# A change to a kernel

A Trainium2 kernel in raw Bass. Each change is traced through the code before it is run; then its result is given, and at the end why.

## The inputs

The reference program's inputs, by name, type and shape:

~~~text
x: float32 [625, 1024]
src: int32 [10625]
dst: int32 [10625]
edge_type_8: int32 [10625]
edge_weight: float32 [10625]
L0_gnn_W: float32 [1024, 1024]
L0_mix_Wq: float32 [1024, 1024]
L0_mix_Wk: float32 [1024, 1024]
L0_mix_Wv: float32 [1024, 1024]
L0_mix_proj: float32 [1024, 256]
L0_ffn_router_w: float32 [1024, 16]
L0_ffn_router_b: float32 [16]
L0_ffn_w_gate: float32 [16, 1024, 1408]
L0_ffn_w_up: float32 [16, 1024, 1408]
L0_ffn_w_down: float32 [16, 1408, 1024]
L0_ffn_sw_gate: float32 [1024, 1408]
L0_ffn_sw_up: float32 [1024, 1408]
L0_ffn_sw_down: float32 [1408, 1024]
L1_gnn_weight: float32 [8, 1024, 1024]
L1_gnn_root: float32 [1024, 1024]
L1_gnn_bias: float32 [1024]
L1_gnn_w_gate: float32 [2048, 1024]
L1_gnn_b_gate: float32 [1024]
L1_mix_Wqkv: float32 [1024, 3072]
L1_mix_bqkv: float32 [3072]
L1_mix_Wout: float32 [1024, 1024]
L1_mix_bout: float32 [1024]
L1_mix_omega: float32 [64, 256]
L1_ffn_w_router: float32 [1024, 8]
L1_ffn_w1: float32 [8, 1024, 64]
L1_ffn_w3: float32 [8, 1024, 64]
L1_ffn_w2: float32 [8, 64, 1024]
L1_ffn_ws1: float32 [1024, 64]
L1_ffn_ws3: float32 [1024, 64]
L1_ffn_ws2: float32 [64, 1024]
~~~

## The kernel

This version passes the check below. Parts that the changes do not touch are left out, as marked.

~~~python
import concourse.bass as bass
from concourse import mybir
ALU = mybir.AluOpType
ACT = mybir.ActivationFunctionType
F32 = mybir.dt.float32
F32R = mybir.dt.float32r
BF16 = mybir.dt.bfloat16
I32 = mybir.dt.int32
U32 = mybir.dt.uint32
U16 = mybir.dt.uint16
AX = mybir.AxisListType.X
N, D, T, TP = 625, 1024, 5, 125
NT, H = 628, 314
KD = D // 128
EC = 85
NCH, NBK = 123, 40
NG, GC = 32, 3
NW = NG * GC
E0, C0, F0 = 16, 98, 1408
FB = F0 // 128
# ... lines 21 to 24 left out
class Sig:
    def __init__(self, nc, name, step=1):
        self.name, self.sem, self.step, self.n, self.at = name, nc.alloc_semaphore(name), step, 0, {}
    def up(self, *keys):
        self.n += self.step
        for k in keys:
            self.at[k] = self.n
        return self.sem, self.step
# ... lines 33 to 42 left out
        self.e, self.counting, self.had = e, counting, {}
    def wait_ge(self, sig, *key):
        v = sig.n if not key else sig.at.get(key[0], 0) if self.counting else sig.at[key[0]]
        if v > self.had.get(sig.name, 0):
            self.e.wait_ge(sig.sem, v)
            self.had[sig.name] = v
class Banks:
    def __init__(self, nc):
        self.ps = nc.alloc_psum_tensor("ps", [128, 8, 512], F32)
# ... lines 52 to 54 left out
        self.next, self.held, self.group, self.need, self.outs = 0, set(), {}, {}, {}
        self.last = [None] * 8
# ... lines 57 to 65 left out
        got, at = [], self.next
# ... lines 67 to 80 left out
        self.group[key] = got
        return got
    def before(self, key, i=None):
        return self.need[key][i] if i is not None else [x for y in self.need[key] for x in y]
    def out(self, key, i=0, tag=None):
        self.outs.setdefault((key, i), []).append(tag)
        return self.emptied[self.group[key][i]].sem, 1
    def done(self, key, i=0, tag=None):
        return self.emptied[self.group[key][i]], (key, i, tag)
    def empty(self, key, i=0):
        return self.emptied[self.group[key][i]], ("all", key, i)
    def one(self, b, rows=128, a=0, n=512):
        return self.ps[0:rows, b, a:a + n]
# ... lines 94 to 102 left out
class Weights:
# ... lines 104 to 108 left out
    def place(self, raws, rings):
        for r in range(3):
            mine = [c for c in self.all if c.region == r]
            was, held, slot, i = {}, {}, 0, 0
# ... lines 113 to 126 left out
    def due(self, key, done):
        i = self.of[key]
        r = self.all[i].region
        end = min(i + len(self.rings[r]), len(self.all))
# ... lines 131 to 135 left out
        self.nc, self.base, self.size = nc, (nc.sbuf_base + 31) // 32 * 32, size
        nc.alloc_sbuf_tensor("slab", [128, size // 4], F32)
    def at(self, name, off, n, dt=F32):
        assert off % 32 == 0 and off + n * (2 if dt in (BF16, U16) else 4) <= self.size, (name, off, n)
        return self.nc.alloc_sbuf_tensor_at(name, [128, n], dt, offset=self.base + off)[:, :]
# ... lines 141 to 148 left out
def tt(e, out, x, y, op):
    return e.tensor_tensor(out, x, y, op)
def ts(e, out, x, s1, s2, op0, op1=None):
    return e.tensor_scalar(out, x, s1, s2, op0) if op1 is None else e.tensor_scalar(out, x, s1, s2, op0, op1)
def stt(e, out, x, s, y, op0, op1):
    return e.scalar_tensor_tensor(out=out, in0=x, scalar=s, in1=y, op0=op0, op1=op1)
# ... lines 155 to 162 left out
class Program:
# ... lines 164 to 173 left out
        self.ps = Banks(nc)
# ... lines 175 to 182 left out
        self.ident, self.iota = m["cst"][:, 0:128], m["cst"][:, 128:128 + NT]
# ... lines 184 to 186 left out
    def memory(self, nc):
# ... lines 188 to 197 left out
        def at(name, off, n, dt=F32):
            m[name] = M.at(name, off, n, dt)
# ... lines 200 to 202 left out
        R1, R2, R3, U, W = self.oR1, self.oR2, self.oR3, self.oU, self.oW
# ... lines 204 to 221 left out
        pair("proj", U, 2048)
        pair("xk", R3, 2048)
        pair("g", R3, 2048)
        pair("gq", U, 2048)
        pair("kv0", R3, 2048)
        pair("kf", R3 + 16384, 1280)
        pair("qf", R3 + 26624, 1256)
        at("hx0", R3 + 36672, 320)
        at("hx1", R3 + 37952, 320)
        at("Aw", R2, T * NT)
        pair("A", R3 + 15168, 3140)
        pair("aw", R2 + 12576, 3140)
        for i in range(5):
            at(f"od{i}", U + i * 2528, NT, F32R)
        for i in range(12):
            at(f"lc{i}", U + 16736 + i * 512 if i < 7 else R2 + 37696 + (i - 7) * 512, 128, F32R)
        for i in range(4):
            for j, n in enumerate(("lh", "ll")):
# ... lines 240 to 251 stand in the diff
            at(f"bod{i}", R3 + 30336 + i * 1280, NT, BF16)
        for i in range(4):
            at(f"blc{i}", R3 + 39296 + i * 256, 128, BF16)
# ... lines 255 to 266 left out
        for i in range(2):
            at(f"eo{i}", U + i * 4096, 1024)
        pair("hid", U + 8192, 2 * NT)
        for i in range(7):
            at(f"yg{i}", R3 + i * 4096, 1024)
        for i, n in enumerate(("zk", "zq")):
            pair(n, U + i * 10048, 2 * NT)
# ... lines 274 to 368 left out
    def s(self, name):
        if name not in self.sigs:
            self.sigs[name] = Sig(self.nc, name)
        return self.sigs[name]
# ... lines 373 to 377 left out
    def weights(self):
        a, m = self.a, self.m
        W = self.W = Weights(m)
# ... lines 381 to 524 left out
    def sync(self, e):
# ... lines 526 to 528 left out
        for i, n in enumerate(("src", "dst", "edge_type_8")):
            e.dma_start(m["ei"][0:TP, i * EC:(i + 1) * EC], a[n].rearrange("(p c) -> p c", p=TP)).then_inc(*self.landed(n).up(0))
# ... lines 531 to 592 left out
    def Tt(self, k, t, name="T"):
        s = slice(k * NT + t * TP, k * NT + (t + 1) * TP)
        return self.m[name + "_h"][:, s], self.m[name + "_l"][:, s]
    def t_pair(self, q, key):
        b, = self.ps.take(key, 1, 2)
        for emptied in self.ps.before(key):
            q.wait_ge(*emptied)
        return self.ps.halves(b)
    def t_trn(self, q, key, name="T", slot=None):
        outs = self.t_pair(q, key)
        if slot is not None:
# ... lines 604 to 606 left out
        for k in range(KD):
            c = slice(k * 128, (k + 1) * 128)
            ins = mm3(q.e, outs, (hi[:, c], lo[:, c]), self.Tk(k, name), k == 0, k == KD - 1)
            if k == KD - 1:
                ins.then_inc(*self.s("product").up(key))
# ... lines 612 to 618 stand in the diff
            self.ps.held, self.ps.next = set(range(8)) - set(was), was[0]
        bs = self.ps.take(group, T)
        if slot is not None:
# ... lines 622 to 627 stand in the diff
                if ready:
                    q.wait_ge(*ready(k))
                for t in range(T):
                    if k == 0:
                        for emptied in self.ps.before(group, t):
                            q.wait_ge(*emptied)
                    c = slice(j * 512, (j + 1) * 512)
                    ins = mm3(q.e, [self.ps.one(bs[t], TP)], lhs(k, t), [(hi[:, c], lo[:, c])], k == 0, k == nk - 1)
                    if k == nk - 1:
                        ins.then_inc(*self.s("product").up((*group, "t", t), key))
                    elif t == T - 1 and j == min(2, nk - 2 * i) - 1:
                        ins.then_inc(*self.s("product").up(key))
                    if slot is not None:
                        self.t_tally(q, slot + k * T + t)
        self.ps.held = set()
    def v_add_x1(self, q, group, h, t):
# ... lines 644 to 646 left out
        tt(q.e, self.x[:, c], self.ps.one(self.ps.group[group][t], TP), self.x[:, c], ALU.add).then_inc(*self.ps.out(group, t))
    def v_add_x(self, q, group, h, stats=None):
# ... lines 649 to 670 left out
        e, m, ps = q.e, self.m, self.ps
# ... lines 672 to 682 left out
    def t_count(self, q, name, nb, scan):
        e, m, ps = q.e, self.m, self.ps
        tot = scan[0:TP, EC - 1:nb * EC:EC]
        b, = ps.take(("counts", name), 1)
        for emptied in ps.before(("counts", name)):
            q.wait_ge(*emptied)
        q.wait_ge(self.s("sorted"), (name, "scan"))
        mm(e, ps.one(b, TP, 0, nb), m["trib"][0:TP, 0:TP], tot, True, True)
        mm(e, ps.one(b, TP, 64, nb), m["oneb"][0:TP, 0:TP], tot, True, True).then_inc(*self.s("sort_sums").up(name))
    def t_chunk_ends(self, q):
        e, m, ps = q.e, self.m, self.ps
        b, = ps.take("chunks", 1)
        for emptied in ps.before("chunks"):
            q.wait_ge(*emptied)
        q.wait_ge(self.landed("cst"), 0)
        q.wait_ge(self.s("sorted"), "chunk ends")
        mm(e, ps.one(b, 128, 0, NCH + 1), m["ones"][0:NCH, :], m["dg"][0:NCH, :], True, True).then_inc(*self.s("sort_sums").up("chunks"))
# ... lines 700 to 704 left out
    def v_keep(self, q, n, name):
        for i in range(4):
            c = slice(i * 512, (i + 1) * 512)
# ... lines 708 to 718 stand in the diff
        self.a_norms(q, 0)
    def v_features(self, q):
        e, m, S = q.e, self.m, self.s("sorted")
        srcf, dstf, typf, w_, bk, blk = (m[n][0:TP, :] for n in ("srcf", "dstf", "typf", "w", "bk", "blk"))
        e.memset(m["none"], -1.0).then_inc(*S.up("none"))
        e.memset(m["ones"].bitcast(F32), 1.0).then_inc(*S.up("ones"))
        e.memset(m["oneb"], 1.0).then_inc(*S.up("oneb"))
        e.memset(m["zrow"], 0.0).then_inc(*self.s("row_of_zeros").up(0))
        q.wait_ge(self.landed("src"), 0)
        e.tensor_copy(srcf, m["ei"][0:TP, 0:EC]).then_inc(*S.up("srcf"))
        q.wait_ge(self.landed("dst"), 0)
        e.tensor_copy(dstf, m["ei"][0:TP, EC:2 * EC]).then_inc(*S.up("dstf"))
        q.wait_ge(self.landed("edge_type_8"), 0)
        e.tensor_copy(typf, m["ei"][0:TP, 2 * EC:]).then_inc(*S.up("typf"))
        q.wait_ge(S, "srcf")
        ts(e, blk, srcf, float(TP), None, ALU.is_ge).then_inc(*S.up())
        for j in range(2, T):
            q.wait_ge(S)
            stt(e, blk, srcf, float(TP * j), blk, ALU.is_ge, ALU.add).then_inc(*S.up("blk"))
        dat = m["dat"][0:TP, :].rearrange("p (c f) -> p c f", f=4)
        q.wait_ge(S)
        stt(e, dat[:, :, 0], blk, -float(TP), srcf, ALU.mult, ALU.add)
        e.tensor_copy(dat[:, :, 1], dstf)
        q.wait_ge(self.landed("edge_weight"), 0)
# ... lines 743 to 788 stand in the diff
        e.tensor_copy(nch, n32).then_inc(*S.up())
        q.wait_ge(S)
        e.tensor_tensor_scan(end, one, nch, 0.0, ALU.mult, ALU.add).then_inc(*S.up())
        q.wait_ge(S)
        tt(e, nch, end, nch, ALU.subtract).then_inc(*S.up())
# ... lines 794 to 803 stand in the diff
        st = m[st][0:TP, 0:(b - a) * EC].rearrange("p (b c) -> p b c", b=b - a)
        q.wait_ge(S)
# ... lines 806 to 813 stand in the diff
        q.wait_ge(S)
        ts(e, idx, pos, 1.0 / 128, 1.0 / 256 - 0.5, ALU.mult, ALU.add).then_inc(*S.up())
        q.wait_ge(S)
        e.tensor_copy(tmp, idx).then_inc(*S.up())
        q.wait_ge(S)
        stt(e, pos, tmp, -128.0, pos, ALU.mult, ALU.add).then_inc(*S.up())
        q.wait_ge(S)
        stt(e, pos, pos, float(nch), tmp, ALU.mult, ALU.add).then_inc(*S.up())
        q.wait_ge(S)
        e.tensor_copy(idx, pos).then_inc(*S.up(key))
    def v_sort(self, q, step):
# ... lines 825 to 850 stand in the diff
            q.wait_ge(S)
# ... lines 852 to 865 stand in the diff
        e.dma_start(self.d_edges.rearrange("(p c) f -> p (c f)", p=128), m["none"]).then_inc(*self.landed("no_edges").up(1))
        for o in range(KD):
            self.p_low(q, ("Wk", o))
        q.wait_ge(self.s("sorted"), "widx")
        q.wait_ge(self.s("sorted"), "dat")
        q.wait_ge(self.landed("no_edges"), 1)
        for c in range(EC):
            to = bass.IndirectOffsetOnAxis(ap=m["widx"][0:TP, c:c + 1].bitcast(U32), axis=0)
            e.indirect_dma_start(self.d_wedges, to, m["dat"][0:TP, 4 * c:4 * c + 4], None).then_inc(*self.landed("weighted_edges").up(c))
        q.wait_ge(self.landed("weighted_edges"), EC - 1)
        e.dma_start(m["se"], wedges).then_inc(*self.landed("sorted_edges").up(0))
    def p_scatter(self, q, part):
        q.wait_ge(self.s("sorted"), "idx")
        for c in range(part * 10, min(part * 10 + 10, EC)):
            to = bass.IndirectOffsetOnAxis(ap=self.m["idx"][0:TP, c:c + 1].bitcast(U32), axis=0)
# ... lines 881 to 892 left out
        e, ps = q.e, self.ps
# ... lines 894 to 903 left out
    def a_deviation(self, q, L):
        q.wait_ge(self.s("deviation"), (L, "var"))
        q.e.activation(self.m["r1"][0:TP, :], self.m["r0"][0:TP, :], ACT.Sqrt).then_inc(*self.s("root").up(L))
# ... lines 907 to 915 left out
        e, m, ps = q.e, self.m, self.ps
# ... lines 917 to 927 left out
    def v_layernorm(self, q, L):
        e, m, ps = q.e, self.m, self.ps
        buf, keep = self.layernorm_of(L)
        S = self.s("deviation")
        x = rows(self.x, T)
        mv = m["mv"][0:TP, :].rearrange("p (t s) -> p t s", t=T)
        r0, r1, r2, rs = (m[n][0:TP, :] for n in ("r0", "r1", "r2", "nrm"))
        for t in range(T):
            q.wait_ge(self.s("stats"), self.stats_at)
            e.bn_aggr(mv[:, t, :], m["st"][0:TP, t * 12:(t + 1) * 12]).then_inc(*S.up())
        q.wait_ge(S)
        ts(e, r0, m["mv"][0:TP, 1:2 * T:2], EPS, None, ALU.add).then_inc(*S.up((L, "var")))
        q.wait_ge(self.s("root"), L)
        e.reciprocal(r2, r1).then_inc(*S.up())
        q.wait_ge(S)
        tt(e, r1, r2, r2, ALU.mult).then_inc(*S.up())
        q.wait_ge(S)
        tt(e, r1, r1, r0, ALU.mult).then_inc(*S.up())
        q.wait_ge(S)
        ts(e, r1, r1, -0.5, 1.5, ALU.mult, ALU.add).then_inc(*S.up())
        q.wait_ge(S)
        tt(e, rs, r2, r1, ALU.mult).then_inc(*S.up())
# ... lines 950 to 955 left out
        def norm(t):
# ... lines 957 to 964 left out
            ts(e, buf[t], x[:, t, :], m["mv"][0:TP, 2 * t:2 * t + 1], rs[:, t:t + 1], ALU.subtract, ALU.mult).then_inc(*self.s("normalized").up((L, t)))
# ... lines 966 to 988 left out
        m, ps = self.m, self.ps
# ... lines 990 to 1000 left out
    def t_mix0(self, q):
        e, m, ps = q.e, self.m, self.ps
        S = self.s("mix0_sums")
        q.wait_ge(*ps.done("Wk", 3, "low"))
        for t in range(T):
            b, = ps.take(("kf", t), 1)
            for emptied in ps.before(("kf", t)):
# ... lines 1008 to 1010 left out
            for k in range(KD):
                R = [(m["g_h"][:, k * 256:(k + 1) * 256], m["g_l"][:, k * 256:(k + 1) * 256])]
                ins = mm3(e, [ps.one(b, TP, 0, 256)], self.Tt(k, t), R, k == 0, k == KD - 1)
# ... lines 1014 to 1019 left out
        for k in range(KD):
            b, = ps.take(("xk", k), 1)
            for emptied in ps.before(("xk", k)):
# ... lines 1023 to 1029 left out
        for c in range(2):
            outs = self.t_pair(q, ("qf", c))
            for k in range(KD):
# ... lines 1033 to 1039 stand in the diff
            q.wait_ge(*emptied)
        for k in range(KD):
            hi, lo = self.t_chunk(q, ("WvT", k))
# ... lines 1043 to 1049 left out
        for emptied in ps.before("zs"):
            q.wait_ge(*emptied)
        q.wait_ge(self.s("sorted"), "ones")
        q.wait_ge(self.s("elu_low"), ("qf", 1, 1))
        for t in range(T):
            for c in range(2):
                L = self.Tt(c, t, "qf")
# ... lines 1057 to 1062 stand in the diff
            for t in range(T):
                for emptied in ps.before(("num", h), t):
                    q.wait_ge(*emptied)
                for c in range(2):
                    w = slice(c * 1024 + h * 512, c * 1024 + (h + 1) * 512)
                    ins = mm3(e, [ps.one(bs[t], TP)], self.Tt(c, t, "qf"), [(m["kv0_h"][:, w], m["kv0_l"][:, w])], c == 0, c == 1)
                ins.then_inc(*S.up(("num", h, t)))
    def a_elu(self, q, piece):
        e, ps = q.e, self.ps
        group, h, _, x0, x1, hi, _ = piece
# ... lines 1073 to 1079 left out
    def a_mix0(self, q):
        e, m, ps = q.e, self.m, self.ps
# ... lines 1082 to 1087 left out
        for k in range(KD):
            q.wait_ge(self.s("mix0_sums"), ("xk", k))
# ... lines 1090 to 1092 left out
        for h in range(2):
            for i in range(4):
                self.a_high(q, ("W0", h, i))
            for t in range(T):
                q.wait_ge(self.s("product"), ("W0", h, "t", t))
                e.activation(self.spread(h, t)[0], ps.one(ps.group["W0", h][t], TP), ACT.Copy).then_inc(*ps.out(("W0", h), t, "high"))
# ... lines 1099 to 1103 left out
        q.wait_ge(self.s("row_of_zeros"), 0)
        e.dma_start(self.ei[0:E0 * C0, :].rearrange("(p r) (c d) -> p (r c) d", p=112, d=128),
                    m["zrow"][0:112, :].unsqueeze(1).to_broadcast([112, 112, 128])).then_inc(*self.landed("no_tokens").up(0))
# ... lines 1107 to 1113 left out
    def v_elu(self, q, piece):
        e, ps = q.e, self.ps
        group, h, src, x0, x1, hi, lo = piece
# ... lines 1117 to 1123 left out
        q.wait_ge(self.s("mix0_sums"), group)
        ts(e, x0, src(), 0.0, None, ALU.min).then_inc(*self.s("elu_min").up(key))
        q.wait_ge(self.s("elu_exp"), key)
        stt(e, x1, src(), 0.0, x1, ALU.max, ALU.add).then_inc(*ps.out(group, 0, h))
# ... lines 1128 to 1130 left out
    def v_mix0(self, q):
        e, m, ps = q.e, self.m, self.ps
# ... lines 1133 to 1141 left out
            lo_of(e, m["xk_l"][:, c], ps.one(ps.group["xk", k][0], 128, 0, 256), m["xk_h"][:, c]).then_inc(*ps.out(("xk", k), 0, "low"))
        for piece in pieces[T:]:
            self.v_elu(q, piece)
# ... lines 1145 to 1159 stand in the diff
            lo_of(e, m["kv0_l"][:, c], ps.one(ps.group["kv"][i]), m["kv0_h"][:, c]).then_inc(*ps.out("kv", i, "low"))
        nrm = m["nrm"][0:TP, :]
        q.wait_ge(self.s("mix0_sums"), "zs")
# ... lines 1163 to 1168 stand in the diff
        q.wait_ge(self.s("edge_weights"), "high")
        lo_of(e, m["sw_l"], se[:, :, 2], m["sw_h"]).then_inc(*self.s("edge_weights").up("low"))
        for c in range(5):
            self.v_targets(q, c)
        for h in range(2):
            for t in range(T):
                c = slice(t * D + h * 512, t * D + (h + 1) * 512)
                q.wait_ge(self.s("mix0_sums"), ("num", h, t))
                q.wait_ge(self.s("over_sum"), 0)
                stt(e, self.x[:, c], ps.one(ps.group["num", h][t], TP), nrm[:, t:t + 1], self.x[:, c], ALU.mult, ALU.add).then_inc(*ps.out(("num", h), t))
        self.xd = ps.done(("num", 1), T - 1)
    def t_adjacency(self, q):
        e, m, ps = q.e, self.m, self.ps
        for g in range(NG):
            outs = self.t_pair(q, ("weight", g))
            for c in range(g * GC, (g + 1) * GC):
                od = m[f"od{c % 5}"]
                q.wait_ge(self.s("targets"), c)
                for j, n in enumerate(("lh", "ll")):
                    q.wait_ge(self.s("sources_weighted"), (("high", "low")[j], c))
                    for h in range(2):
                        ins = mm(e, outs[h][0:TP], m[f"{n}{c % 4}"][:, 0:TP], od[:, h * H:(h + 1) * H], c == g * GC and j == 0, c == g * GC + GC - 1 and j == 1)
                ins.then_inc(*self.s("chunk").up(c))
    def a_adjacency(self, q):
        e, m, ps = q.e, self.m, self.ps
        for c in range(NW):
            lc, lh, ll = m[f"lc{c % 12}"], m[f"lh{c % 4}"], m[f"ll{c % 4}"]
            q.wait_ge(self.s("sources"), c)
            q.wait_ge(self.s("edge_weights"), "low")
            if c < 4:
                q.wait_ge(self.s("mix0_sums"), ("qf", 1))
            else:
                q.wait_ge(self.s("chunk"), c - 4)
            e.activation(lh, lc.bitcast(F32), ACT.Copy, scale=m["sw_h"][:, c:c + 1].bitcast(F32)).then_inc(*self.s("sources_weighted").up(("high", c)))
            e.activation(ll, lc.bitcast(F32), ACT.Copy, scale=m["sw_l"][:, c:c + 1].bitcast(F32)).then_inc(*self.s("sources_weighted").up(("low", c)))
    def v_targets(self, q, c):
        if c < 5:
            q.wait_ge(self.s("mix0_sums"), ("qf", 1))
        else:
            q.wait_ge(self.s("chunk"), c - 5)
        ts(q.e, self.m[f"od{c % 5}"], self.iota, self.m["se"][:, 4 * c + 1:4 * c + 2], None, ALU.is_equal).then_inc(*self.s("targets").up(c))
    def v_adjacency(self, q):
        e, m, ps, regs = q.e, self.m, self.ps, self.regs
        for g in range(NG):
            for c in range(g * GC + 5, min(g * GC + 8, NW)):
                self.v_targets(q, c)
            if g % 8 == 0:
                q.wait_ge(self.s("sorted"), "off")
                e.reg_load(regs, m["off"][0:1, g:g + 8])
            q.wait_ge(self.s("chunk"), g * GC + GC - 1)
            if g:
                q.wait_ge(*ps.done(("weight", g - 1)))
            else:
                q.wait_ge(self.s("zeros"), "Aw")
            v = e.snap(regs[g % 8], min_val=0, max_val=(T - 1) * NT)
            o = two(m["Aw"][0:TP, bass.ds(v, NT)])
            tt(e, o, ps.two(ps.group["weight", g][0], slice(0, TP)), o, ALU.add).then_inc(*ps.out(("weight", g)))
    def p_adjacency(self, q):
        e, m = q.e, self.m
        se = m["se"].rearrange("p (c f) -> p c f", f=4)
        q.wait_ge(self.landed("sorted_edges"), 0)
        q.wait_ge(self.s("mix0_sums"), ("qf", 1))
        for c in range(NW):
            if c > 11:
                q.wait_ge(self.s("sources_weighted"), ("low", c - 12))
            elif c > 6:
                q.wait_ge(self.s("product"), ("W0", 1, 3))
            e.tensor_scalar(m[f"lc{c % 12}"], self.iota[:, 0:128], se[:, c, 0:1], None, ALU.is_equal).then_inc(*self.s("sources").up(c))
    def by_targets(self, n, t):
        return self.m[n][0:TP, :].rearrange("p (s n) -> p s n", s=T)[:, :, t * TP:(t + 1) * TP]
    def t_spread(self, q):
        e, m, ps = q.e, self.m, self.ps
        for t in range(T):
            bs = ps.take(("agg", t), 2)
            for emptied in ps.before(("agg", t)):
# ... lines 1244 to 1249 left out
    def a_spread(self, q):
        e, m = q.e, self.m
        for t in range(T):
            q.wait_ge(*self.ps.done(("weight", NG - 1)))
            e.activation(self.by_targets("aw_h", t), self.by_targets("Aw", t), ACT.Copy).then_inc(*self.s("A_high").up(t))
        self.a_high(q, ("om", 0))
    def v_spread(self, q):
        e, m, ps = q.e, self.m, self.ps
        for t in range(T):
            q.wait_ge(self.s("A_high"), t)
            lo_of(e, self.by_targets("aw_l", t), self.by_targets("Aw", t), self.by_targets("aw_h", t)).then_inc(*self.s("A_low").up(t))
        for t in range(T):
            for h in range(2):
# ... lines 1263 to 1265 left out
                tt(e, self.x[:, c], ps.one(ps.group["agg", t][h], TP), self.x[:, c], ALU.add).then_inc(*ps.out(("agg", t), h))
# ... lines 1267 to 1271 left out
        e, m, ps = q.e, self.m, self.ps
# ... lines 1273 to 1301 left out
    def a_route(self, q, R, step):
# ... lines 1303 to 1305 left out
        if step == 2:
            ne = (16, 8)[R]
            q.wait_ge(self.s("routed"), (R, "shifted"))
            q.e.activation(m["pr"][0:TP, 0:T * ne], m["lg"][0:TP, 0:T * ne], ACT.Exp).then_inc(*self.s("exp_logits").up(R))
# ... lines 1310 to 1315 left out
    def v_route(self, q, R, step):
        e, m, ps, S = q.e, self.m, self.ps, self.s("routed")
        ne = (16, 8)[R]
        lg, pr = (m[n][0:TP, 0:T * ne].rearrange("p (t e) -> p t e", t=T) for n in ("lg", "pr"))
# ... lines 1320 to 1329 left out
        if step == 1:
            q.wait_ge(self.s("turned_logits"), R)
            for t in range(T):
                src = ps.one(ps.group["logits", R][t // 4], TP, (t % 4) * 128, ne)
                e.tensor_copy(lg[:, t, :], src).then_inc(*ps.out(("logits", R), t // 4))
        if step == 2:
            q.wait_ge(*ps.done(("logits", R), 1))
            q.wait_ge(*ps.done(("logits", R), 0))
            e.tensor_reduce(m5, lg, AX, ALU.max).then_inc(*S.up())
            q.wait_ge(S)
            tt(e, lg, lg, wide(m5), ALU.subtract).then_inc(*S.up((R, "shifted")))
        if step == 3:
            q.wait_ge(self.s("exp_logits"), R)
            e.tensor_reduce(m5, pr, AX, ALU.add).then_inc(*S.up())
# ... lines 1344 to 1346 left out
            tt(e, pr, pr, wide(m5), ALU.mult).then_inc(*S.up())
            q.wait_ge(S)
            for t in range(T):
                e.max(v8[:, t, :], pr[:, t, :]).then_inc(*S.up())
            q.wait_ge(S)
            for t in range(T):
                e.max_index(i8[:, t, :], v8[:, t, :], pr[:, t, :]).then_inc(*S.up())
        if step == 4:
# ... lines 1355 to 1358 left out
            for k, n in enumerate(("o1", "o2")):
                o = m[n][0:TP, 0:T * ne].rearrange("p (t e) -> p t e", t=T)
                tt(e, o, iot, i8f[:, :, k:k + 1].to_broadcast([TP, T, ne]), ALU.is_equal).then_inc(*S.up((R, "best")))
# ... lines 1362 to 1369 left out
    def v_chosen(self, q):
        e, m, S = q.e, self.m, self.s("routed")
# ... lines 1372 to 1374 left out
        e.tensor_reduce(m5, v8[:, :, 0:2], AX, ALU.add).then_inc(*S.up())
        q.wait_ge(S)
        ts(e, m5, m5, 1e-9, None, ALU.add).then_inc(*S.up())
# ... lines 1378 to 1380 left out
        tt(e, v2, v8[:, :, 0:2], m5.unsqueeze(2).to_broadcast([TP, T, 2]), ALU.mult).then_inc(*S.up())
        tt(e, m["cb"][0:TP, :], m["o1"][0:TP, :], m["o2"][0:TP, :], ALU.add).then_inc(*S.up((0, "chosen")))
    def v_places(self, q, step):
        e, m, ps, S = q.e, self.m, self.ps, self.s("routed")
        pf, wi, sd, sg, sdp = (m[n][0:TP, :] for n in ("pos", "wi", "sd", "sg_", "sdp"))
        r3 = lambda z: z.rearrange("p (t k) -> p t k", t=T)
        if step == 6:
            q1, pos = m["q1"][0:TP, :], r3(pf)
            q.wait_ge(self.s("place_sums"), 0)
            for k, n in enumerate(("o1", "o2")):
                q.wait_ge(S)
                tt(e, q1, ps.one(ps.group["places"][0], TP, 0, 80), m[n][0:TP, :], ALU.mult).then_inc(*ps.out("places", 0, k))
                q.wait_ge(*ps.done("places", 0, k))
                e.tensor_reduce(pos[:, :, k], q1.rearrange("p (t e) -> p t e", t=T), AX, ALU.add).then_inc(*S.up())
        if step == 7:
# ... lines 1396 to 1399 left out
            ts(e, sdp, self.iota[0:TP, 0:2 * T], float(TP), m["bcol"][0:TP, 33:34], ALU.mult, ALU.add).then_inc(*S.up())
            q.wait_ge(S)
            ts(e, sdp, sdp, float(E0 * C0), None, ALU.add).then_inc(*S.up())
            q.wait_ge(S)
            tt(e, sd, sg, sdp, ALU.subtract).then_inc(*S.up())
            q.wait_ge(S)
            tt(e, sd, sd, wi, ALU.mult).then_inc(*S.up())
            q.wait_ge(S)
            tt(e, sd, sd, sdp, ALU.add).then_inc(*S.up())
            q.wait_ge(S)
            e.tensor_copy(m["sdi"][0:TP, :], sd).then_inc(*S.up("to"))
            ts(e, pf, pf, float(C0 - 1), None, ALU.min).then_inc(*S.up())
            q.wait_ge(S)
            stt(e, r3(sg), i8k, float(C0), r3(pf), ALU.mult, ALU.add).then_inc(*S.up())
            q.wait_ge(S)
            e.tensor_copy(m["sgi"][0:TP, :], sg).then_inc(*S.up("from"))
            tt(e, m["vs"][0:TP, :], m["vs"][0:TP, :], wi, ALU.mult).then_inc(*S.up("share"))
        if step > 7:
# ... lines 1418 to 1421 left out
            tt(e, self.x[:, c], self.x[:, c], m["xn"][0:TP, c], ALU.add).then_inc(*self.s("x_plus_xn").up(t))
# ... lines 1423 to 1436 left out
        e, m, ps = q.e, self.m, self.ps
# ... lines 1438 to 1453 left out
    def v_unit(self, q, i):
        e, m, ps = q.e, self.m, self.ps
# ... lines 1456 to 1458 left out
        elif kind == "up":
# ... lines 1460 to 1465 left out
            tt(e, two(m["hf"]), ps.two(ps.group["swu", z][0]), two(m["sg"]), ALU.mult).then_inc(*ps.out(("swu", z)))
# ... lines 1467 to 1469 left out
        else:
            self.v_low(q, ("swd", f0, z, 0))
            last = f0 + 2 >= FB
            self.v_add_x(q, ("swd", f0, z), z, 2 if last and z else None)
            if last and not z:
# ... lines 1475 to 1477 left out
    def t_experts(self, q):
        e, m, ps = q.e, self.m, self.ps
        q.wait_ge(*self.T_ready(1))
        self.t_route(q, 0, 0)
        for i in range(11):
            if i > 3:
                self.t_route(q, 0, i + 1)
# ... lines 1485 to 1496 stand in the diff
            self.t_up(q, "wg", x)
            if x:
# ... lines 1499 to 1511 left out
    def t_enter(self, q, x):
        ps, xin = self.ps, self.m["xin"]
        bs = ps.take(("enter", x), 2)
        for emptied in ps.before(("enter", x)):
# ... lines 1516 to 1521 left out
        ps = self.ps
# ... lines 1523 to 1534 left out
        ps = self.ps
# ... lines 1536 to 1544 left out
        ps = self.ps
# ... lines 1546 to 1557 left out
        e, m, ps = q.e, self.m, self.ps
# ... lines 1559 to 1603 left out
    def a_entered(self, q, x, j):
        hi, _, src = self.entered(x, j)
        q.wait_ge(self.s("turned_tokens"), x)
        if x > 1:
# ... lines 1608 to 1614 stand in the diff
        q.wait_ge(*self.ps.done(("enter", x), j, "high"))
        lo_of(q.e, lo, src, hi).then_inc(*self.ps.out(("enter", x), j, "low"))
    def turned(self, x, j):
# ... lines 1618 to 1640 left out
    def v_experts(self, q):
        e, m, ps = q.e, self.m, self.ps
        self.v_route(q, 0, 0)
        for i in range(11):
            if i > 3:
                self.v_route(q, 0, i + 1)
# ... lines 1647 to 1658 stand in the diff
        for x in range(E0 + 1):
            if x < E0:
                for k in range(KD):
# ... lines 1662 to 1688 left out
    def v_product(self, q, x, i):
        m, ps = self.m, self.ps
# ... lines 1691 to 1695 left out
        tt(q.e, m["eh"][0:C0, a:b], ps.one(ps.group["wu", x][i], C0, 0, b - a), m["eg"][0:C0, a:b], ALU.mult).then_inc(*ps.out(("wu", x), i))
    def v_combine(self, q, t):
        m = self.m
        c = slice(t * D, (t + 1) * D)
        for k in range(2):
# ... lines 1701 to 1704 left out
            stt(q.e, self.x[:, c], m[f"yg{i % 7}"][0:TP, :], m["vs"][0:TP, i:i + 1], self.x[:, c], ALU.mult, ALU.add).then_inc(*self.s("combined").up(i))
# ... lines 1706 to 1734 left out
    def blocks(self):
        keys = [("Wout", h, i) for h in range(2) for i in range(4)] + [("root", o) for o in range(KD)]
        n = 0
        for b, key in enumerate(keys):
            size = 10 if b < 8 else 8
# ... lines 1740 to 1742 left out
        ps = self.ps
# ... lines 1744 to 1747 left out
        m, ps = self.m, self.ps
# ... lines 1749 to 1763 left out
    def a_signs(self, q, chunks):
        m = self.m
        for c in chunks:
# ... lines 1767 to 1769 left out
            q.e.activation(m[f"bod{c % 8}"], self.iota, ACT.Sign, bias=m["bias"][:, c:c + 1]).then_inc(*self.s("chunk_signs").up(c))
    def v_tally(self, q, c):
        m, ps = self.m, self.ps
# ... lines 1773 to 1786 left out
    def v_slots(self, q):
        e, m, S = q.e, self.m, self.s("slots")
        bkr, nxt = m["bkr"][:, 0:NCH], m["bkr"][:, 1:NCH + 1]
        same, slot = m["same"], m["bslot"]
        q.wait_ge(self.s("feature_low"), ("q", 7, 1))
        e.memset(same[:, 0:1], 0.0).then_inc(*S.up())
        tt(e, same[:, 1:NCH + 1], bkr, nxt, ALU.is_equal).then_inc(*S.up())
        stt(e, slot, self.iota[:, 0:NCH], float(NBK + 1), bkr, ALU.add, ALU.subtract).then_inc(*S.up())
        q.wait_ge(S)
        tt(e, slot, slot, same[:, 1:NCH + 1], ALU.mult).then_inc(*S.up())
        q.wait_ge(S)
        tt(e, slot, slot, bkr, ALU.add).then_inc(*S.up())
        q.wait_ge(S)
        ts(e, m["brows"], slot, 128.0, None, ALU.mult).then_inc(*S.up("rows"))
        q.wait_ge(self.landed("chunks_again"), 0)
        ts(e, m["bias"], m["seb"].rearrange("p (c f) -> p c f", f=4)[:, :, 1], -1.0, -0.5, ALU.mult, ALU.add).then_inc(*self.s("chunk_bias").up(0))
    def p_tallies(self, q):
# ... lines 1804 to 1806 left out
        q.wait_ge(self.landed("edges"), EC - 1)
        e.dma_start(m["seb"], self.d_edges.rearrange("(p c) f -> p (c f)", p=128)).then_inc(*self.landed("chunks_again").up(0))
        q.wait_ge(self.landed("chunks_again"), 0)
        for c in range(NCH):
# ... lines 1811 to 1815 left out
            e.tensor_scalar(m[f"blc{c % 5}"], self.iota[:, 0:128], seb[:, c, 0:1], None, ALU.is_equal).then_inc(*self.s("chunk_sources").up(c))
# ... lines 1817 to 1831 left out
        e, m, ps = q.e, self.m, self.ps
# ... lines 1833 to 1866 left out
        m, ps = self.m, self.ps
# ... lines 1868 to 1877 left out
        m, ps = self.m, self.ps
# ... lines 1879 to 1888 left out
        m, ps = self.m, self.ps
# ... lines 1890 to 1902 left out
        ps = self.ps
# ... lines 1904 to 1912 left out
        m, ps = self.m, self.ps
# ... lines 1914 to 1923 left out
        ps = self.ps
# ... lines 1925 to 1933 left out
        e, m, ps = q.e, self.m, self.ps
# ... lines 1935 to 1946 left out
        m, ps = self.m, self.ps
# ... lines 1948 to 1954 left out
        e, m, ps = q.e, self.m, self.ps
# ... lines 1956 to 1971 left out
        e, m, ps = q.e, self.m, self.ps
# ... lines 1973 to 1981 left out
    def a_attention(self, q):
        e, m, ps = q.e, self.m, self.ps
        q.wait_ge(self.landed("edges"), EC - 1)
# ... lines 1985 to 2063 left out
    def a_out(self, q, p, s):
        num = (slice(0, 64), slice(64, 128))[s]
        q.wait_ge(self.s("attention_sums"), ("out", p, s))
        q.wait_ge(self.landed("kept_norm"), 3)
        q.e.activation(two(self.m["oT"][num, p * NT:(p + 1) * NT]), self.ps.two(self.ps.group["out", p, s][0], num), ACT.Copy).then_inc(*self.ps.out(("out", p, s), 0, "num"))
    def v_out(self, q, p, s):
        num, den = ((slice(0, 64), slice(64, 128)), (slice(64, 128), slice(0, 64)))[s]
# ... lines 2071 to 2074 left out
        ts(q.e, rt[num], self.ps.two(self.ps.group["out", p, s][0], den), 1e-6, None, ALU.add).then_inc(*self.ps.out(("out", p, s), 0, "den"))
    def v_tail(self, q, p):
        m, ps = self.m, self.ps
# ... lines 2078 to 2084 left out
        tt(q.e, o, o, rt, ALU.mult).then_inc(*self.s("attended").up(p))
    def v_attention(self, q):
        e, m, ps = q.e, self.m, self.ps
# ... lines 2088 to 2169 left out
        e, m, ps = q.e, self.m, self.ps
# ... lines 2171 to 2203 left out
        m, ps = self.m, self.ps
# ... lines 2205 to 2208 left out
        m, ps = self.m, self.ps
# ... lines 2210 to 2218 left out
        m, ps = self.m, self.ps
# ... lines 2220 to 2235 left out
        e, m, ps = q.e, self.m, self.ps
# ... lines 2237 to 2291 left out
        e, m, ps = q.e, self.m, self.ps
# ... lines 2293 to 2309 left out
        ps = self.ps
# ... lines 2311 to 2318 left out
        e, m, ps = q.e, self.m, self.ps
# ... lines 2320 to 2332 left out
        e, m, ps = q.e, self.m, self.ps
# ... lines 2334 to 2359 left out
        ps = self.ps
# ... lines 2361 to 2399 left out
        e, m, ps = q.e, self.m, self.ps
# ... lines 2401 to 2424 left out
        e, m, ps = q.e, self.m, self.ps
# ... lines 2426 to 2456 left out
    def v_weighted(self, q):
        e, m, S = q.e, self.m, self.s("routed")
        ne = 8
        cwa = m["cwa"][0:TP, :].rearrange("p (t e) -> p t e", t=T)
        o1, o2 = (m[n][0:TP, 0:T * ne].rearrange("p (t e) -> p t e", t=T) for n in ("o1", "o2"))
        pr = m["pr"][0:TP, 0:T * ne].rearrange("p (t e) -> p t e", t=T)
# ... lines 2463 to 2526 left out
~~~

## The check

Each version is built for the chip and then run in the instruction-level simulator with its race detector on. The run must end, and the outputs must be finite and agree with the reference within bounds. A version can fail by a data race, a semaphore race, a deadlock, NaN or inf, wrong values, a read of memory that it has not written, or a refusal by the build. The simulator fills memory that was never written with NaN and refuses most reads of bytes that still belong to an earlier tile.

## Change 1, to the kernel above

~~~diff
--- before.py
+++ after.py
@@ -240,12 +240,10 @@
                 at(f"{n}{i}", U + 12640 + (2 * i + j) * 512, 128, F32R)
         at("wsoh", R2, T * EC, BF16)
         at("wssc", R2 + 864, T * EC, BF16)
-        at("wsmk", R2 + 1728, T * EC, BF16)
         at("wst", R2 + 2592, T * EC)
-        at("soh", R3 + 2560, NBK * EC, BF16)
-        at("ssc", R3 + 9376, NBK * EC, BF16)
-        at("smk", R3 + 16192, NBK * EC, BF16)
-        at("st1", R3 + 16192, NBK // 2 * EC)
+        at("soh", U, NBK * EC, BF16)
+        at("ssc", U + 6816, NBK * EC, BF16)
+        at("st1", U + 13632, NBK // 2 * EC)
         for i in range(4):
             at(f"acc{i}", R3 + 20224 + i * 2528, NT)
         for i in range(7):
@@ -612,7 +610,7 @@
             if slot is not None:
                 self.t_tally(q, slot + k)
         self.ps.held = set()
-    def t_nat(self, q, name, h, nk, lhs, ready=None, more=(), slot=None):
+    def t_nat(self, q, name, h, nk, lhs, ready=None, more=(), slot=None, last=None):
         group = (name, *more, h)
         if slot:
             was = self.ps.group[(name, *more, 0)]
@@ -622,6 +620,8 @@
             self.ps.held = set(bs)
         for i in range((nk + 1) // 2):
             key = (name, *more, h, i)
+            if last and i == 3:
+                last()
             hi, lo = self.t_chunk(q, key)
             for j in range(min(2, nk - 2 * i)):
                 k = 2 * i + j
@@ -708,11 +708,13 @@
             q.wait_ge(*self.ps.done(n, i, "high"))
             lo_of(q.e, self.m[name + "_l"][:, c], self.ps.one(self.ps.group[n][i]), self.m[name + "_h"][:, c]).then_inc(*self.ps.out(n, i, "low"))
     def a_features(self, q):
+        q.wait_ge(self.s("row_of_zeros"), 0)
+        q.e.activation(self.m["r1"][0:1, :], self.m["zrow"][0:1, 0:T], ACT.Sqrt).then_inc(*self.s("root").up("table"))
         for i in range(2):
             self.a_high(q, ("proj", i))
         for o in range(KD):
             self.a_high(q, ("Wk", o))
-            if o == 5:
+            if o == 3:
                 self.a_deviation(q, 0)
         self.a_layernorm(q, 0)
         self.a_keep(q, "Wk", "g")
@@ -743,46 +745,59 @@
         e.tensor_copy(dat[:, :, 2], w_)
         e.tensor_copy(dat[:, :, 3], typf).then_inc(*S.up("dat"))
         q.wait_ge(self.landed("cst"), 0)
-        q.wait_ge(self.s("scan_mask"), 1)
         self.v_buckets(q, T, blk, "wsoh")
-        self.v_rank(q, "weighted", "wsoh", "wssc", "wsmk")
+        self.v_rank(q, "weighted", 0, T, "wsoh", "wssc")
         q.wait_ge(self.landed("tri"), 0)
         e.tensor_copy(m["trib"], m["tri"]).then_inc(*S.up("trib"))
         self.v_low(q, ("proj", 0))
         self.v_low(q, ("proj", 1))
+        end, base = self.v_ends(q, "weighted", T, 1, 128 * GC, "wssc")
+        off, at = m["off"][0:1, :], m["o2"][0:1, 0:NG]
+        ts(e, at, self.iota[0:1, 0:NG], end[0:1, 0:1], None, ALU.is_ge).then_inc(*S.up())
+        for b in range(1, T - 1):
+            q.wait_ge(S)
+            stt(e, at, self.iota[0:1, 0:NG], end[0:1, b:b + 1], at, ALU.is_ge, ALU.add).then_inc(*S.up())
+        q.wait_ge(S)
+        ts(e, off, at, float(NT), None, ALU.mult).then_inc(*S.up("off"))
+        self.v_placed(q, "weighted", 0, T, base)
+        self.v_positions(q, "weighted", T, bk)
+        self.v_index(q, bk, w_, NW, m["widx"], "widx")
         q.wait_ge(self.landed("x"), 0)
         for t in range(T):
             for c in range(2):
                 self.v_stats(q, 0, t, c)
         self.xd = self.s("stats"), self.stats_at
-        end, base = self.v_ends(q, "weighted", T, 128 * GC)
-        off, at = m["off"][0:1, :], m["o2"][0:1, 0:NG]
-        ts(e, at, self.iota[0:1, 0:NG], end[0:1, 0:1], None, ALU.is_ge).then_inc(*S.up())
-        for b in range(1, T - 1):
-            q.wait_ge(S)
-            stt(e, at, self.iota[0:1, 0:NG], end[0:1, b:b + 1], at, ALU.is_ge, ALU.add).then_inc(*S.up())
-        q.wait_ge(S)
-        ts(e, off, at, float(NT), None, ALU.mult).then_inc(*S.up("off"))
-        self.v_positions(q, "weighted", 0, T, base, bk)
-        self.v_index(q, bk, w_, NW, m["widx"], "widx")
         self.v_layernorm(q, 0)
     def v_buckets(self, q, nb, bucket, soh):
         q.wait_ge(self.s("sorted"))
         tt(q.e, self.m[soh][0:TP, :].rearrange("p (b c) -> p b c", b=nb), self.iota[0:TP, 0:nb].unsqueeze(2).to_broadcast([TP, nb, EC]),
            bucket.unsqueeze(1).to_broadcast([TP, nb, EC]), ALU.is_equal).then_inc(*self.s("sorted").up())
-    def v_rank(self, q, name, soh, ssc, smk):
-        m = self.m
+    def v_rank(self, q, name, a, b, soh, ssc):
+        c = slice(a * EC, b * EC)
         q.wait_ge(self.s("sorted"))
-        q.e.tensor_tensor_scan(m[ssc][0:TP, :], m[smk][0:TP, :], m[soh][0:TP, :], 0.0, ALU.mult, ALU.add).then_inc(*self.s("sorted").up((name, "scan")))
-    def v_ends(self, q, name, nb, size):
+        q.e.tensor_tensor_scan(self.m[ssc][0:TP, c], self.m["oneb"][0:TP, 0:1].to_broadcast([TP, (b - a) * EC]), self.m[soh][0:TP, c],
+                               0.0, ALU.mult, ALU.add).then_inc(*self.s("sorted").up((name, "scan")))
+    def v_ends(self, q, name, nb, parts, size, scan):
         e, m, ps, S = q.e, self.m, self.ps, self.s("sorted")
-        nch, end, base, n32 = m["lg"][0:TP, 0:nb], m["lg"][0:TP, NBK:NBK + nb], m["pr"][0:TP, 0:nb], m["n32"][0:TP, 0:nb]
-        one = m["o1"][0:TP, 0:nb]
+        nch, end, base, n32, one, had = (m[n][0:TP, i:i + nb] for n, i in (("lg", 0), ("lg", NBK), ("pr", 0), ("n32", 0), ("o1", 0), ("o2", 0)))
+        by = lambda z: z.rearrange("p (z b) -> p z b", z=parts)
         group = ("counts", name)
+        b = ps.group[group][0]
+        before, total = ps.one(b, TP, 0, nb), ps.one(b, TP, 64, nb)
+        own = m[scan][0:TP, EC - 1:nb * EC:EC]
         e.memset(one, 1.0).then_inc(*S.up())
-        b = ps.group[group][0]
         q.wait_ge(self.s("sort_sums"), name)
-        ts(e, nch, ps.one(b, TP, 64, nb), 1.0, 1.0 / size, ALU.max, ALU.mult).then_inc(*S.up())
+        e.tensor_copy(end, total).then_inc(*S.up())
+        tt(e, had, before, own, ALU.add).then_inc(*S.up())
+        q.wait_ge(S)
+        e.tensor_copy(nch, end).then_inc(*S.up())
+        e.tensor_copy(base, before).then_inc(*ps.out(group))
+        q.wait_ge(S)
+        q.wait_ge(*ps.done(group))
+        tt(e, by(nch)[:, :, 1:], by(end)[:, :, 1:], by(end)[:, :, 0:nb // parts - 1], ALU.subtract).then_inc(*S.up())
+        tt(e, by(base)[:, :, 1:], by(base)[:, :, 1:], by(had)[:, :, 0:nb // parts - 1], ALU.subtract).then_inc(*S.up())
+        q.wait_ge(S)
+        ts(e, nch, nch, 1.0, 1.0 / size, ALU.max, ALU.mult).then_inc(*S.up())
         q.wait_ge(S)
         ts(e, n32, nch, 0.5 - 0.5 / size, None, ALU.add).then_inc(*S.up())
         q.wait_ge(S)
@@ -794,10 +809,9 @@
         q.wait_ge(S)
         ts(e, nch, nch, float(size), -1.0, ALU.mult, ALU.add).then_inc(*S.up())
         q.wait_ge(S)
-        tt(e, base, ps.one(b, TP, 0, nb), nch, ALU.add).then_inc(*ps.out(group))
-        q.wait_ge(*ps.done(group))
+        tt(e, base, base, nch, ALU.add).then_inc(*S.up())
         return end, base
-    def v_positions(self, q, name, a, b, base, pos):
+    def v_placed(self, q, name, a, b, base):
         e, m, S = q.e, self.m, self.s("sorted")
         soh, ssc, st = {"weighted": ("wsoh", "wssc", "wst"), "related": ("soh", "ssc", "st1")}[name]
         of = lambda n: m[n][0:TP, a * EC:b * EC].rearrange("p (b c) -> p b c", b=b - a)
@@ -806,8 +820,10 @@
         tt(e, st, of(ssc), base[:, a:b].unsqueeze(2).to_broadcast([TP, b - a, EC]), ALU.add).then_inc(*S.up())
         q.wait_ge(S)
         tt(e, st, st, of(soh), ALU.mult).then_inc(*S.up())
-        q.wait_ge(S)
-        e.tensor_reduce(pos, st.rearrange("p b c -> p c b"), AX, ALU.add).then_inc(*S.up())
+    def v_positions(self, q, name, nb, pos):
+        st = self.m[{"weighted": "wst", "related": "st1"}[name]][0:TP, 0:nb * EC]
+        q.wait_ge(self.s("sorted"))
+        q.e.tensor_reduce(pos, st.rearrange("p (b c) -> p c b", b=nb), AX, ALU.add).then_inc(*self.s("sorted").up())
     def v_index(self, q, pos, tmp, nch, idx, key):
         e, S = q.e, self.s("sorted")
         idx = idx[0:TP, :]
@@ -825,26 +841,27 @@
         e, m, S = q.e, self.m, self.s("sorted")
         typf, bk, blk = (m[n][0:TP, :] for n in ("typf", "bk", "blk"))
         if step == 0:
-            q.wait_ge(self.s("mix0_sums"), ("num", 1, T - 1))
-            e.memset(m["smk"][0:TP, :], 1.0).then_inc(*S.up())
-            q.wait_ge(S)
-            e.memset(m["smk"][0:TP, 0:NBK * EC:EC], 0.0).then_inc(*S.up())
+            q.wait_ge(self.s("mix0_sums"), ("qf", 1))
             stt(e, bk, typf, float(T), blk, ALU.mult, ALU.add).then_inc(*S.up())
+            self.v_buckets(q, NBK, bk, "soh")
         if step == 1:
-            self.v_buckets(q, NBK, bk, "soh")
+            self.v_rank(q, "related", 0, NBK // 2, "soh", "ssc")
         if step == 2:
-            self.v_rank(q, "related", "soh", "ssc", "smk")
+            self.v_rank(q, "related", NBK // 2, NBK, "soh", "ssc")
         if step == 3:
-            self.ends = self.v_ends(q, "related", NBK, 128)
+            self.ends = self.v_ends(q, "related", NBK, 2, 128, "ssc")
         if step == 4:
-            self.v_positions(q, "related", 0, NBK // 2, self.ends[1], bk)
+            self.v_placed(q, "related", 0, NBK // 2, self.ends[1])
         if step == 5:
-            self.v_positions(q, "related", NBK // 2, NBK, self.ends[1], blk)
+            self.v_positions(q, "related", NBK // 2, bk)
+        if step == 6:
+            self.v_placed(q, "related", NBK // 2, NBK, self.ends[1])
+        if step == 7:
+            self.v_positions(q, "related", NBK // 2, blk)
             q.wait_ge(S)
             tt(e, bk, bk, blk, ALU.add).then_inc(*S.up())
-        if step == 6:
             self.v_index(q, bk, blk, NCH, m["idx"], "idx")
-        if step == 7:
+        if step == 8:
             cl = m["o2"][0:NCH, 0:NBK]
             q.wait_ge(self.landed("bcol"), 0)
             ts(e, cl, m["lg"][0:NCH, NBK:2 * NBK], m["bcol"][0:NCH, 33:34], None, ALU.is_le).then_inc(*S.up())
@@ -852,14 +869,11 @@
             e.tensor_reduce(m["m5"][0:NCH, 0:1], cl, AX, ALU.add).then_inc(*S.up())
             q.wait_ge(S)
             ts(e, m["dg"][0:NCH, :], self.ident[0:NCH, 0:NCH + 1], m["m5"][0:NCH, 0:1], None, ALU.mult).then_inc(*S.up("chunk ends"))
-        if step == 8:
+        if step == 9:
             q.wait_ge(self.s("sort_sums"), "chunks")
             e.tensor_copy(m["bkr"], self.ps.one(self.ps.group["chunks"][0], 128, 0, NCH + 1)).then_inc(*self.ps.out("chunks"))
     def p_sort(self, q):
         e, m = q.e, self.m
-        e.memset(m["wsmk"][0:TP, :], 1.0).then_inc(*self.s("scan_mask").up(0))
-        q.wait_ge(self.s("scan_mask"), 0)
-        e.memset(m["wsmk"][0:TP, 0:T * EC:EC], 0.0).then_inc(*self.s("scan_mask").up(1))
         q.wait_ge(self.s("sorted"), "none")
         wedges = self.d_wedges.rearrange("(p c) f -> p (c f)", p=128)
         e.dma_start(wedges, m["none"][:, 0:NW * 4]).then_inc(*self.landed("no_edges").up(0))
@@ -1033,7 +1047,7 @@
                 w = slice(k * 256 + c * 128, k * 256 + (c + 1) * 128)
                 ins = mm3(e, outs, (m["gq_h"][:, w], m["gq_l"][:, w]), self.Tk(k), k == 0, k == KD - 1)
             ins.then_inc(*S.up(("qf", c)))
-        self.t_nat(q, "W0", 0, KD, self.Tt)
+        self.t_nat(q, "W0", 0, KD, self.Tt, last=lambda: self.t_count(q, "related", NBK, m["ssc"]))
         self.t_nat(q, "W0", 1, KD, self.Tt)
         bs = ps.take("kv", 4)
         for emptied in ps.before("kv"):
@@ -1057,6 +1071,7 @@
                 for j in range(2):
                     ins = mm(e, ps.one(b, TP, t * 100, 100), L[j], m["ones"][:, 0:100], c == 0 and j == 0, c == 1 and j == 1)
         ins.then_inc(*S.up("zs"))
+        self.t_chunk_ends(q)
         q.wait_ge(*ps.done("kv", 3, "low"))
         for h in range(2):
             bs = ps.take(("num", h), T)
@@ -1145,15 +1160,17 @@
         for h in range(2):
             for i in range(4):
                 self.v_low(q, ("W0", h, i))
+                self.v_sort(q, 4 * h + i)
             for t in range(T):
                 hi, lo = self.spread(h, t)
                 q.wait_ge(*ps.done(("W0", h), t, "high"))
                 lo_of(e, lo, ps.one(ps.group["W0", h][t], TP), hi).then_inc(*ps.out(("W0", h), t, "low"))
+        self.v_sort(q, 8)
         for k in range(KD):
             self.v_low(q, ("WvT", k))
-            if k == 2:
+            if k < T:
                 q.wait_ge(self.s("product"), ("W0", 1, 3))
-                e.memset(m["Aw"][0:TP, :], 0.0).then_inc(*self.s("zeros").up("Aw"))
+                e.memset(m["Aw"][0:TP, k * NT:(k + 1) * NT], 0.0).then_inc(*self.s("zeros").up("Aw"))
         for i in range(4):
             c = slice(i * 512, (i + 1) * 512)
             q.wait_ge(*ps.done("kv", i, "high"))
@@ -1163,6 +1180,7 @@
         ts(e, nrm, ps.one(ps.group["zs"][0], TP, 0, 500)[:, 0:500:100], 1e-8, None, ALU.add).then_inc(*ps.out("zs"))
         q.wait_ge(*ps.done("zs"))
         e.reciprocal(nrm, nrm).then_inc(*self.s("over_sum").up(0))
+        self.v_sort(q, 9)
         se = m["se"].rearrange("p (c f) -> p c f", f=4)
         q.wait_ge(self.landed("sorted_edges"), 0)
         e.tensor_copy(m["sw_h"], se[:, :, 2]).then_inc(*self.s("edge_weights").up("high"))
@@ -1485,12 +1503,8 @@
             self.t_unit(q, i)
             if i < 4:
                 self.t_route(q, 0, i + 1)
-            if i == 5:
-                self.t_count(q, "related", NBK, m["ssc"])
         for i in range(11, 14):
             self.t_unit(q, i)
-            if i == 12:
-                self.t_chunk_ends(q)
         self.t_enter(q, 0)
         u = 14
         for x in range(E0):
@@ -1608,7 +1622,6 @@
             q.wait_ge(self.s("product"), ("wu", x - 2, KD - 1))
         else:
             q.wait_ge(self.s("turned_logits"), 0)
-            q.wait_ge(self.s("sorted"), "idx")
         q.e.activation(hi, src, ACT.Copy).then_inc(*self.ps.out(("enter", x), j, "high"))
     def v_entered(self, q, x, j):
         hi, lo, src = self.entered(x, j)
@@ -1647,12 +1660,9 @@
             self.v_unit(q, i)
             if i < 4:
                 self.v_route(q, 0, i + 1)
-            if 2 < i < 11:
-                self.v_sort(q, i - 3)
         self.v_route(q, 0, 12)
         for i in range(11, 14):
             self.v_unit(q, i)
-        self.v_sort(q, 8)
         for j in range(2):
             self.v_entered(q, 0, j)
         u = 14
~~~

### Trace

1. The hunks, in diff order:
- `memory`: the masks `wsmk` and `smk` go. `soh`, `ssc`, `st1` move from R3 to U, U+6816, U+13632.
- `t_nat`: new `last` callback, called at i == 3.
- `a_features`: a Sqrt from `zrow` into `r1[0:1]`, with `root` up "table"; `a_deviation` moves from o == 5 to o == 3.
- `v_features`: ends, positions and index come before the stats.
- `v_rank`, `v_ends`: maskless scan over `oneb`, differences taken afterwards; new `had` in `o2`.
- `v_placed` and `v_positions` are split; `v_sort` has ten steps; `p_sort` loses its memsets.
- `t_mix0`: `t_count` inside W0 half 0; `t_chunk_ends` after `zs`.
- `v_mix0`: the sort steps are spread through it; the `Aw` memset is cut into five.
- `t_experts`, `a_entered`, `v_experts`: sort calls and the "idx" wait go.

2. Does the table preload disturb `root`? Step size is 1, so "table" is 1 and `up(L)` for L = 0 becomes 2. `q.wait_ge(self.s("root"), L)` looks up the key, so layernorm waits for 2. The source is written by `e.memset(m["zrow"], 0.0)` and the read follows `q.wait_ge(self.s("row_of_zeros"), 0)`. Of these two ScalarE writes to `r1`, the second waits for "var". Closed.

3. Is the arithmetic without a mask right? For weighted, nb = 5, the scan runs over 425 columns. Each of 85 edges per partition matches one bucket, so the count is at most 85, exact in BF16. Let B and O be the cumulative earlier-partition count and own count. The wanted base for b is (B_b − B_{b−1}) − O_{b−1}. `had` is B+O, and `base[1:]` subtracts `had[:-1]`, which is that value. `nch` similarly becomes the difference of totals. Column 0 of each part stays. For related, `parts=2` gives 20 buckets per part, matching two `v_rank` calls at columns 0..1699 and 1700..3399. `"oneb"` is memset on VectorE, and `q.wait_ge(self.s("sorted"))` precedes the scan. The values agree.

4. Is the counts bank released before its reads end? `end` and `had` read PSUM first; `q.wait_ge(S)` waits for both; only then does `e.tensor_copy(base, before).then_inc(*ps.out(group))` run. `had` has one PSUM input and one SBUF input, which is the number the Trainium skill's PSUM page permits. `q.wait_ge(*ps.done(group))` precedes the use of `base`. `at` reuses `o2` after several waits on S. Closed.

5. Does the callback deadlock? VectorE's calls in half 0, in order: low 0, sort 0, low 1, sort 1, low 2, sort 2, low 3, sort 3. TensorE at i == 3 waits for `("related","scan")`, whose final value is the second scan, in sort 2. Sort 2 needs nothing from chunk 3. TensorE then posts `sort_sums`, for which sort 3 waits. The group has five banks and `take` adds one, six of eight. The body of `take` is left out, but two live groups fit. No cycle appears.

6. Chunk ends: sort 8 runs before the `WvT` lows, while TensorE reaches `t_chunk_ends` after `zs`. Sort 9 waits for "chunks", which TensorE posts before `num`; the `num` reads on VectorE come later. No cycle.

7. The five `Aw` memsets cover 5 × 628 columns, and `zeros` "Aw" ends at the fifth. `v_adjacency` waits for that. Closed.

8. The new addresses in bytes from U:
- `soh`: 40·85·2 = 6800, so 0..6800.
- `ssc`: 6816..13616.
- `st1`: 20·85·4 = 6800, so 13632..20432.
Other holders of U in this phase:
- `od0..4`: 0..12640 (5 × 2528).
- `lh`/`ll`: 12640 + 8·512, so 12640..16736.
- `lc0..6`: 16736 + 7·512, so 16736..20320.
All three overlap the sort buffers.

9. `od` against `soh`/`ssc`: `v_targets` is on VectorE after `self.v_sort(q, 9)`, and TensorE's reads of `ssc` are finished since sort 3 waits for `sort_sums`. In between are waits on S. Ordered.

10. `lh`/`ll` against `ssc`/`st1`: ScalarE writes them after `q.wait_ge(self.s("edge_weights"), "low")`, which VectorE posts after sort 9. Ordered.

11. `lc0..6` against `st1`: who orders GpSimd's writes? `p_adjacency` waits for `sorted_edges`, then `q.wait_ge(self.s("mix0_sums"), ("qf", 1))`. At c = 0..6 neither branch applies: `if c > 11`, `elif c > 6`. So `lc0`, at 16736, is written as soon as "qf" 1 is done. At c = 7 it waits for W0 product (1, 3) and moves to R2; at c = 12 it waits for `sources_weighted`.
VectorE's `v_sort` step 0 waits for the same ("qf", 1). Step 4 (h = 1, i = 0) writes 13632..20432 in `v_placed`; step 5 reads it, step 6 writes it again, step 7 reads it. No wait on `sorted` stands in `p_adjacency`, and no wait on `sources` stands in the sort.

12. Might GpSimd's queue order place the sort first? The list that calls the `p_` methods is left out and the diff does not change it. `p_scatter` waits for `"idx"`. In the passing version that key was raised in `v_experts`. If `v_adjacency` precedes `v_experts`, as routing on x after the edge sum implies, `p_scatter` could not precede `p_adjacency`: the chunks need `lc` first. So `p_scatter` gives no protection. `p_sort` ends with `sorted_edges` from `widx`, long before. An explicit wait on product (W0, 1, 3) at c = 7 further suggests that nothing earlier on that queue waited so far, and even that product would not cover step 7, issued after the low part of chunk (1, 3).

13. Would a lucky timing save it? If `lc0` is written before step 4, `st1` overwrites it before ScalarE reads `lc`, because ScalarE waits for `edge_weights` "low", after sort 9. If `lc` is written during steps 4 to 7, the sort's positions are damaged. Either way the accesses are unordered, since engines are joined only by semaphores.

14. The removed "idx" wait in `a_entered` went with the sort's R3 buffers; no printed access there needs it now. `scan_mask` has neither a raiser nor a waiter left in the printed lines.

15. Ranking: the certain fault is `st1` on VectorE against `lc0..6` on GpSimd at U+16736..20320, with nothing ordering the two. Wrong values or wild indices would follow, but the race detector should meet the unordered writes first. The expected outcome is a data race in SBUF.

Verdict before the run: it fails with a data race (chance of passing: 5 in 100).

### Result

The version failed with a data race.

~~~text
RaceCondition: Single-core race (core 0)
WRITE(st1_140) without proper synchronization with prior op WRITE(lc0_115) which is Pool instruction #102, but this WRITE is only synchronized with Pool instructions through #15.
Prior Instruction I-27309 :  PL TensorScalarPtr wait:S[mix0_sums]>=15 out=[dt.float32r@lc0_115_set:[[128, 128], [1, 128]]] in=[dt.float32@cst_237_set+128:[[756, 128], [1, 128]], dt.float32@se_256_set:[[384, 128], [1, 1]]] op0=AluOpType.is_equal reverse0=False op1=AluOpType.bypass reverse1=False apply_transpose=False is_tensor_scalar_addr=False is_scalar_tensor_tensor=False is_tensor_tensor_scan=False negate_second_output=False  update:S[sources]++1
Current Instruction I-22625 : DVE TensorTensor wait:S[sorted]>=57 out=[dt.float32@st1_140_set:[[1700, 125], [1, 1700]]] in=[dt.bfloat16@ssc_139_set:[[3400, 125], [1, 1700]], dt.float32@pr_285_set:[[80, 125], [1, 20], [0, 85]]] op=AluOpType.add  update:S[sorted]++1
~~~

## Trying a fix

Steps 11 and 13 found this: I-27309 is the `lc0` write in `p_adjacency`, waiting for `mix0_sums` 15; I-22625 is the `st1` write in `v_placed`. `p_adjacency` must wait for `sorted` "idx", raised after the last read of `st1`; this covers `lc0` to `lc6`.

~~~diff
--- before.py
+++ after.py
@@ -1247,4 +1247,5 @@
         q.wait_ge(self.landed("sorted_edges"), 0)
         q.wait_ge(self.s("mix0_sums"), ("qf", 1))
+        q.wait_ge(self.s("sorted"), "idx")
         for c in range(NW):
             if c > 11:
~~~

VectorE raises "idx" at the end of sort step 7, after both halves of `st1` are written and reduced, so every `lc` write then follows them. Step 7 needs chunk ("W0", 1, 3) but nothing that `p_adjacency` raises, so no cycle shows in the printed lines. The risk is a second fault hidden so far: the earlier addresses of `idx`, `dg` and `bkr`, the landing of `bcol`, or the bank order in left-out lines. Chance of passing: 77 in 100.

The patched version passed the check.

The run confirms that the wait for "idx" closes the race in the simulator; the patched version was not run on a chip. It cures the fault and keeps the change. The overlap of the `lc0` to `lc6` writes with the sort's use of `st1`, which it gives up, was the race itself. The wait for `mix0_sums` 15 is the one that the message prints on the instruction; the wait of `p_adjacency` for `sorted_edges` stands before it and does not order the pair either. By the printed code a key on the last `v_positions` would suffice for this pair; that was not run. The doubts over the earlier addresses, `bcol` and the bank order rested on left-out lines.

## Why change 1 failed

Where two engines touch the same bytes and at least one of them writes, a semaphore path must lead from one access to the other; a shared starting event, here ("qf", 1), gives none. The rule rests on the code and the race detector. In the passing kernel `st1` lay at `R3 + 16192`, outside the bytes of `lc0` to `lc6`, so that wait was enough.

A chip could be harmed too: the Trainium skill's architecture page says engines synchronize only through semaphores.

The trace in hindsight. The forecast was right, by the right cause. Step 8 gave the byte ranges and step 11 decided it; both hold.

Step 12 rested on the left-out list of `p_` calls and guessed that nothing earlier on that queue protected the pair; the message bears the guess out. Step 13 left the order open; the message gives the `lc0` write as the prior one. Step 5 rested on the left-out body of `take`; the patched version keeps those banks and its run ended.

To carry over. When scratch moves into a region that another engine fills early, compare byte ranges with every later tenant, and check that a semaphore path leads from the scratch's last access to the tenant's first write, directly or through other waits, and not merely from the event that starts the scratch's use.
